# A change to a kernel

A Trainium2 kernel in raw Bass. Each change is traced through the code before it is run; then its result is given, and at the end why.

## The inputs

From the reference program:

~~~python
kernel_name = 'mk_cond_resid_d2_seqx_r4_1a945f'
~~~

The reference program's inputs, by name, type and shape:

~~~text
x: float32 [32, 256, 256]
itok_B_0_3: int32 [32]
itok_B_0_2: int32 [32]
L0_cond_lora_A: float32 [4, 16, 256]
L0_cond_lora_B: float32 [4, 256, 16]
L0_cond_lang_embed: float32 [4, 256]
L1_cond_W1: float32 [256, 64]
L1_cond_b1: float32 [64]
L1_cond_v: float32 [64]
~~~

## The kernel

This version passes the check below. Parts that the changes do not touch are left out, as marked.

~~~python
import concourse.bass as bass
from concourse import mybir
from contextlib import ExitStack
import struct
SIZE = (8, 24)
FIRST = (0, 8)
G = max(SIZE)
MOVED = 8
def lora_prompt_pool_kernel(
    nc: bass.Bass,
    x_n: bass.AP,
    x_t: bass.AP,
    w_pack: bass.AP,
    a_nat: bass.AP,
    b_nat: bass.AP,
    b1: bass.AP,
    ids: bass.AP,
    kinds_g: bass.AP,
    out: bass.AP,
    sizes,
):
    fp32 = mybir.dt.float32
# ... lines 23 to 25 left out
    ALU = mybir.AluOpType
    ACT = mybir.ActivationFunctionType
    B, S, D, L, R, A = sizes
    P = 128
    NS = S // P
    ND = D // P
    NT = 3
    V = 4
    RING = 8
    NG = len(SIZE)
    NR = 16
    VY = 8
    REP = 3
    TL = (REP - 1) * R
    TH = REP * R
    K = TH + 2
    F0 = 64
    M = 128
    DZ = D + 2
    NEG = -1e30
    BIG = 1e38
    LOG2E = 1.4426950408889634
    ROUND = 12582912.0
# ... lines 49 to 51 left out
    NUDGE = 6e-5 / LN2
    R0 = 10
    LEAD = 4
    ON_POOL = [b for b in range(B) if b % 2 == 1 and (b < 16 or b in (19, 29, 31))]
    EARLY = (17, 19, 21, 23, 26, 29)
    SLOTS = [b % 2 if b < R0 else (b - R0) % 3 for b in range(B)]
    FREED_BY = [max([a for a in range(b) if SLOTS[a] == SLOTS[b]], default=None) for b in range(B)]
    MINUS_TWO = struct.unpack("<f", struct.pack("<I", 0xBF80BF80))[0]
    ONE_TWO = struct.unpack("<f", struct.pack("<I", 0x3F803F80))[0]
    NUDGE_TWO = struct.unpack("<f", struct.pack("<I", 0x38B538B5))[0]
    ctx = ExitStack()
    with ctx:
        def sb(name, shape, dt=fp32):
            return ctx.enter_context(nc.sbuf_tensor(name, shape, dt))
        def sem(name):
            return ctx.enter_context(nc.semaphore(name))
        x1 = sb("x1", [P, B, NS, DZ])
        xT = sb("xT", [P, RING, ND, S])
        tanh = sb("tanh", [2 * A, V, S])
        tT = sb("tT", [P, V, S], f32r)
        q = sb("q", [P, V, NS, S], f32r)
        yh = sb("yh", [P, VY, NS, DZ], f32r)
        yl = sb("yl", [P, VY, NS, DZ], f32r)
        o = sb("o", [P, V, NS, D])
        w_in = sb("w_in", [P, ND * L * R + ND * A + L * ND * R + ND * L + 1])
        a_in = sb("a_in", [L * R, D])
        b_in = o[0:K, 2:4, :, :].rearrange("p v c d -> p (v c d)")
        wall = sb("wall", [P, L, ND, M])
        wsel = sb("wsel", [P, V, ND, M])
        hB = sb("hB", [K, L * D], f32r)
        rB = o[0:K, 0:2, :, :].rearrange("p v c d -> p (v c d)")
        wallB = sb("wallB", [P, L, D], f32r)
# ... lines 84 to 87 left out
        ones = sb("ones", [P, P])
        spare = sb("spare", [P, 1])
        own = sb("own", [L * R, L])
        fold = sb("fold", [L * R, L, A])
        biasL = sb("biasL", [L + 1, M])
        hot = sb("hot", [L + 1, 2, B])
        bias = sb("bias", [P, B])
        ids_i = sb("ids_i", [L, 2, B], i32)
        ids_f = sb("ids_f", [L, 2, B])
        part = sb("part", [P, 1])
        low = sb("low", [F0, 1])
# ... lines 99 to 119 left out
        g_col = sb("g_col", [P, NG, NS, G])
        zc = sb("zc", [P, 2, NS])
        carry = sb("carry", [P, 2, NS * D])
        rz = sb("rz", [P, 2, NS])
        lB = w_in[:, 0:ND * L * R].rearrange("p (c k) -> p c k", c=ND)
        at = ND * L * R
        w1 = w_in[:, at:at + ND * A].rearrange("p (c a) -> p c a", c=ND)
        at += ND * A
        lAT = w_in[:, at:at + L * ND * R].rearrange("p (l c r) -> p l c r", l=L, c=ND)
        at += L * ND * R
        embT = w_in[:, at:at + ND * L].rearrange("p (c l) -> p c l", c=ND)
        at += ND * L
        v2 = w_in[:, at:at + 1]
        psum = ctx.enter_context(nc.psum_tensor("psum", [P, 8, 512], fp32))
        bank = [psum[:, i, :] for i in range(8)]
        proj_ps = [bank[2], bank[3], bank[0]]
        lora_ps = [bank[4], bank[5], bank[1]]
        score_ps = [bank[6], bank[7]]
        turn_ps = bank[6]
        arg_ps = [bank[0], bank[1]]
        pool_ps = [psum[:, 2 + 2 * k:4 + 2 * k, :] for k in range(3)]
        w_loaded = sem("w_loaded")
        a_loaded = sem("a_loaded")
        b_loaded = sem("b_loaded")
# ... lines 144 to 147 left out
        x_loaded = [sem(f"x_loaded{k}") for k in range(B // 2)]
        consts = sem("consts")
        ident_ready = sem("ident_ready")
        signs_ready = sem("signs_ready")
# ... lines 152 to 161 left out
        bias_mm = sem("bias_mm")
        bias_in = sem("bias_in")
        bias_ready = sem("bias_ready")
        counted = sem("counted")
        cnt_ready = sem("cnt_ready")
        tab_ready = sem("tab_ready")
        hB_ready = sem("hB_ready")
        rB_ready = sem("rB_ready")
        wallB_ready = sem("wallB_ready")
        tT_ones = sem("tT_ones")
        link_d = sem("link_d")
        w_selected = sem("w_selected")
        projected = sem("projected")
        th_ready = sem("th_ready")
        tanh_ready = sem("tanh_ready")
        t_ready = sem("t_ready")
        lora_done = sem("lora_done")
        scored = sem("scored")
        x1_ready = sem("x1_ready")
        carried = sem("carried")
# ... lines 182 to 191 left out
        g_ready = sem("g_ready")
# ... lines 193 to 197 left out
        yh_ready = sem("yh_ready")
        yl_ready = sem("yl_ready")
        pooled = sem("pooled")
# ... lines 201 to 205 left out
        def group(b):
            return 1 if b >= FIRST[1] else 0
        def local(b):
            return b - FIRST[group(b)]
        def on_pool(b):
            return b in ON_POOL
        def pool_adds(b):
            return len([a for a in ON_POOL if a < b])
        def wait_bank(eng, b):
            if on_pool(b):
                eng.wait_ge(carried, pool_adds(b) + 1)
            else:
                eng.wait_ge(x1_ready, b - pool_adds(b) + 1)
        def wait_x1(eng, b):
            if on_pool(b):
# ... lines 221 to 271 left out
        def _(pool):
# ... lines 273 to 312 left out
            def language(b):
                return pool.value_load(ids_i[0:1, 0, b:b + 1], min_val=0, max_val=L - 1)
            def select(b, lang):
                if b >= V:
                    pool.wait_ge(projected, b - V + 1)
                nc.gpsimd.tensor_copy(wsel[:, b % V, :, :], wall[:, bass.ds(lang, 1), :, :].rearrange("p a c n -> p (a c) n")
                                      ).then_inc(w_selected, 1)
            def n_parts(g):
                pool.wait_ge(n_whole, g + 1)
                of = slice(0, SIZE[g])
                nc.gpsimd.tensor_copy(n_part[of, g, 0, :], n_row[of, g, :]).then_inc(parts_link, 1)
                pool.wait_ge(parts_link, 2 * g + 1)
                nc.gpsimd.tensor_tensor(n_part[of, g, 1, :], n_row[of, g, :], n_part[of, g, 0, :], ALU.subtract).then_inc(n_ready, 1)
# ... lines 326 to 331 left out
            def mask_part(n):
                c, t = n // NT, n % NT
                compare, base, step = ((ALU.is_ge, -c * P, 1), (ALU.is_ge, c * P, -1), (ALU.not_equal, c * P, -1))[t]
                nc.gpsimd.affine_select(out=mask[:, t, c, :], in_=mask[:, t, c, :], compare_op=compare, fill=NEG,
                                        base=base, pattern=[[step, S]], channel_multiplier=-step).then_inc(mask_ready, 1)
            def add_lora(b):
                k = pool_adds(b)
                pool.wait_ge(carried, k + 1)
                pool.wait_ge(x_loaded[b // 2], 16)
                nc.gpsimd.tensor_tensor(x1[:, b, :, 0:D], carry[:, k % 2, :].rearrange("p (c d) -> p c d", c=NS), x1[:, b, :, 0:D],
                                        ALU.add).then_inc(x1_pool, 1)
            pool.wait_ge(ids_loaded, 16)
            first = language(0)
            pool.wait_ge(wall_ready, 3)
            for b in range(B):
                select(b, first if b == 0 else language(b))
                if b == 0:
                    nc.gpsimd.affine_select(out=identb[:], in_=ones[:], compare_op=ALU.is_equal, fill=0.0, base=0,
                                            pattern=[[-1, P]], channel_multiplier=1).then_inc(ident_ready, 1)
                if b == 1:
                    nc.gpsimd.memset(mask[:].rearrange("p t c n -> p (t c n)").bitcast(fp32), NUDGE_TWO).then_inc(mask_ready, 1)
                    pool.wait_ge(mask_ready, 1)
                if 2 <= b < 2 + NT * NS:
                    mask_part(b - 2)
                if b >= 8 and on_pool(b - 7):
                    add_lora(b - 7)
                if b == 18:
                    n_parts(0)
                if b == 20:
                    m_parts(0)
            add_lora(B - 3)
            n_parts(1)
# ... lines 364 to 366 left out
        def _(pe):
            def language(b):
                return pe.value_load(ids_i[0:1, 0, b:b + 1], min_val=0, max_val=L - 1)
            def kind_of(b):
                return pe.value_load(ids_i[0:1, 1, b:b + 1], min_val=0, max_val=NT - 1)
            def project(b):
                if b % 2 == 0:
                    pe.wait_ge(xT_loaded[b // 2 % (RING // 2)], 16 * (b // RING + 1))
                pe.wait_ge(w_selected, b + 1)
                if b >= 3:
                    pe.wait_ge(tanh_ready, b - 2)
                    pe.wait_ge(t_ready, b - 2)
                for c in range(ND):
                    last = nc.tensor.matmul(proj_ps[b % 3][:, 0:S], wsel[:, b % V, c, :], xT[:, b % RING, c, :],
                                            start=(c == 0), stop=(c == ND - 1))
                last.then_inc(projected, 1)
            def expand(b, lang):
                pe.wait_ge(t_ready, b + 1)
                if b >= 3:
                    wait_bank(pe, b - 3)
                for s in range(NS):
                    last = nc.tensor.matmul(lora_ps[b % 3][:, s * D:(s + 1) * D], tT[:, b % V, s * P:(s + 1) * P],
                                            wallB[:, bass.ds(lang, 1), :].rearrange("p a n -> p (a n)"), start=True, stop=True)
                last.then_inc(lora_done, 1)
            def score(b):
                pe.wait_ge(tanh_ready, b + 1)
                g, k = group(b), local(b) // 2
                if b == FIRST[1] + 1:
                    pe.wait_ge(cnt_ready, 1)
                nc.tensor.matmul(score_ps[g][:, 0:S], strip[:, G - 2 - 2 * k:G - 2 - 2 * k + P], tanh[:, b // 2 % V, :],
                                 start=(k == 0), stop=(k == SIZE[g] // 2 - 1)).then_inc(scored, 2)
            def keep_warm(n):
                for _ in range(n):
                    nc.tensor.matmul(bank[7][:, :], nc.const_aps.tensor(1.0, (P, P), bf16),
                                     nc.const_aps.tensor(1.0, (P, NS * S), bf16), start=True, stop=True)
# ... lines 402 to 407 left out
            def turn_g(g):
                pe.wait_ge(g_row_ready, g + 1)
                n = SIZE[g]
                for s in range(NS):
                    last = nc.tensor.transpose(turn_ps[:, s * n:(s + 1) * n], g_row[0:n, g, s * P:(s + 1) * P], ident[0:n, 0:n])
                last.then_inc(g_turned, 1)
            def argument(b, kind):
                if b % MOVED == 0:
                    pe.wait_ge(moved[b // MOVED], 64)
                if b == 0:
                    pe.wait_ge(mask_ready, 1 + NT * NS)
                    pe.wait_ge(ident_ready, 4)
                    pe.wait_ge(t_ready, B - 2)
                    pe.wait_ge(tanh_ready, B - 2)
                if b == 1:
                    wait_bank(pe, B - 3)
                if b >= 2:
                    pe.wait_ge(q_ready, b - 1)
                nc.tensor.matmul(arg_ps[b % 2][:, :], identb[:],
                                 mask[:, bass.ds(kind, 1), :, :].rearrange("p a c n -> p (a c n)"),
                                 start=True, stop=False)
                for s in range(NS):
                    last = nc.tensor.matmul(arg_ps[b % 2][:, s * S:(s + 1) * S], n_arg[:, b % NR, s * P:(s + 1) * P],
                                            m_arg[:, b % NR, :], start=False, stop=(s == NS - 1))
                last.then_inc(arg_ready, 1)
            def pool_rows(b):
                pe.wait_ge(q_ready, b + 1)
                pe.wait_ge(yl_ready, b + 1)
                if b == 0:
                    pe.wait_ge(tanh_ready, B)
                    pe.wait_ge(t_ready, B)
                if b == 1:
                    wait_bank(pe, B - 2)
                    wait_bank(pe, B - 1)
# ... lines 442 to 446 left out
                for j in range(NS):
                    for s in range(NS):
                        for k, part_y in enumerate((yh, yl)):
                            last = nc.tensor.matmul(pool_ps[SLOTS[b]][:, j, 0:DZ], q[:, b % V, s, j * P:(j + 1) * P],
                                                    part_y[:, b % VY, s, :], start=(s + k == 0), stop=(s + k == NS))
                last.then_inc(pooled, 1)
            keep_warm(7)
            pe.wait_ge(w_loaded, 16)
            for c in range(ND):
                last = nc.tensor.matmul(bank[0][0:L * R, 0:A], lB[:, c, :], w1[:, c, :], start=(c == 0), stop=(c == ND - 1))
            last.then_inc(G_done, 1)
            keep_warm(2)
            pe.wait_ge(a_loaded, 16)
            pe.wait_ge(G_ready, 1)
            for c in range(ND):
                nc.tensor.matmul(bank[2 + c][:, 0:L * A], a_in[:, c * P:(c + 1) * P],
                                 fold[:].rearrange("k l a -> k (l a)"), start=True, stop=True).then_inc(folded, 1)
            for c in range(ND):
                last = nc.tensor.matmul(bank[1][0:L, 0:A], embT[:, c, :], w1[:, c, :], start=(c == 0), stop=(c == ND - 1))
            last.then_inc(bias_mm, 1)
            keep_warm(2)
            pe.wait_ge(bias_in, 2)
            pe.wait_ge(b1_loaded, 16)
            nc.tensor.matmul(bank[1][:, 128:128 + B], biasL[:], hot[:, 0, :], start=True, stop=True).then_inc(bias_mm, 1)
            keep_warm(1)
            pe.wait_ge(strip_ready, 2)
            langs, kinds = [], []
            for b in range(B - 1):
                project(b)
                if B - 7 <= b < B - 4:
                    langs.append(language(b + 4))
                elif B - 4 <= b < B - 2:
                    kinds.append(kind_of(b - B + 4))
                if b == 2:
                    pe.wait_ge(wallB_ready, 1)
                    pe.wait_ge(tT_ones, 1)
                if b >= 2:
                    expand(b - 2, language(b - 2))
                if b == 4:
                    count()
                if b >= 3 and b % 2 == 1:
                    score(b - 2)
                if b == 15:
                    turn_g(0)
            project(B - 1)
            expand(B - 3, langs[0])
            score(B - 3)
            argument(0, kinds[0])
            expand(B - 2, langs[1])
            score(B - 1)
            expand(B - 1, langs[2])
            argument(1, kinds[1])
            for b in range(B):
                pool_rows(b)
# ... lines 501 to 503 left out
                    turn_g(1)
        @block.scalar
        def _(act):
            act.dma_start(a_in[:], a_nat).then_inc(a_loaded, 16)
            act.dma_start(b_in, b_nat).then_inc(b_loaded, 16)
            act.wait_ge(consts, 1)
            nc.scalar.activation(spare[:], ones[:, 0:1], ACT.Tanh)
            act.wait_ge(bias_in, 1)
            act.dma_start(biasL[L:L + 1, F0:F0 + A], b1).then_inc(b1_loaded, 16)
            act.dma_start(kindr_i[:], kinds_g).then_inc(kinds_loaded, 16)
            act.wait_ge(w_loaded, 16)
# ... lines 515 to 518 left out
            for h in range(2):
                nc.scalar.copy(strip[h * A:(h + 1) * A, G - 2 + h:G - 1 + h], v2[h * A:(h + 1) * A, :]).then_inc(strip_ready, 1)
            nc.scalar.activation(m_arg[:].rearrange("p g n -> p (g n)").bitcast(fp32), ones[:, 0:1].to_broadcast([P, NR * S // 2]),
                                 ACT.Copy, scale=0.0).then_inc(arg_zero, 1)
            act.wait_ge(b_loaded, 16)
            nc.scalar.copy(hB[:], b_in).then_inc(hB_ready, 1)
            act.wait_ge(bias_mm, 2)
            nc.scalar.copy(bias[:], bank[1][:, 128:128 + B]).then_inc(bias_ready, 1)
            act.wait_ge(bias_ready, 1)
            act.wait_ge(tT_ones, 1)
            act.wait_ge(tails_ready, 3)
            def high_t(b):
                act.wait_ge(projected, b + 1)
                if b >= V:
                    act.wait_ge(lora_done, b - V + 1)
                nc.scalar.copy(tT[0:TH, b % V, :], proj_ps[b % 3][0:TH, 0:S]).then_inc(th_ready, 1)
            def squash(b):
                if b >= 2 * V:
                    act.wait_ge(scored, b // 2 * 2 - 2 * V + 2)
                h = b % 2
                nc.scalar.activation(tanh[h * A:(h + 1) * A, b // 2 % V, :], proj_ps[b % 3][F0:F0 + A, 0:S], ACT.Tanh,
                                     bias=bias[F0:F0 + A, b:b + 1]).then_inc(tanh_ready, 1)
            def whole(g):
                act.wait_ge(scored, FIRST[g] + SIZE[g])
                of = slice(0, SIZE[g])
                nc.scalar.activation(n_row[of, g, :], score_ps[g][of, 0:S], ACT.Identity, bias=rounds[of, 0:1], scale=LOG2E
                                     ).then_inc(n_link, 1)
                act.wait_ge(n_link, g + 1)
                nc.scalar.activation(n_row[of, g, :], n_row[of, g, :], ACT.Identity, bias=rounds[of, 1:2]).then_inc(n_whole, 1)
            def grow(g):
                act.wait_ge(f_ready, g + 1)
                nc.scalar.activation(g_row[0:SIZE[g], g, :], f_row[0:SIZE[g], g, :], ACT.Exp).then_inc(g_row_ready, 1)
            def column(g):
                act.wait_ge(g_turned, g + 1)
                n = SIZE[g]
                nc.scalar.copy(g_col[:, g, :, 0:n], turn_ps[:, 0:NS * n].rearrange("p (c b) -> p c b", c=NS)).then_inc(g_ready, 1)
            def high_y(b):
                if b in FIRST:
                    act.wait_ge(g_ready, group(b) + 1)
                wait_x1(act, b)
                if b >= VY:
                    act.wait_ge(pooled, b - VY + 1)
                for s in range(NS):
                    last = nc.scalar.activation(yh[:, b % VY, s, :], x1[:, b, s, :], ACT.Copy,
                                                scale=g_col[:, group(b), s, local(b):local(b) + 1])
                last.then_inc(yh_ready, 1)
            def powers(b):
                act.wait_ge(arg_ready, b + 1)
                if b >= V:
                    act.wait_ge(pooled, b - V + 1)
                nc.scalar.activation(q[:, b % V, :, :].rearrange("p c n -> p (c n)"), arg_ps[b % 2][:], ACT.Exp, scale=LN2
                                     ).then_inc(q_ready, 1)
            def take(b):
                k = pool_adds(b)
                act.wait_ge(lora_done, b + 1)
                if k >= 2:
                    act.wait_ge(x1_pool, k - 1)
                nc.scalar.copy(carry[:, k % 2, :], lora_ps[b % 3][:]).then_inc(carried, 1)
            for b in range(B):
                high_t(b)
                squash(b)
                if b == 5:
                    act.wait_ge(counted, 1)
                    nc.scalar.copy(cnt[:].rearrange("p b c -> p c b"), bank[7][:, 0:NS * B].rearrange("p (c b) -> p c b", c=NS)
                                   ).then_inc(cnt_ready, 1)
                if b >= 3 and on_pool(b - 3) and b < B:
                    take(b - 3)
                if b == 10:
                    whole(0)
                if b == 14:
                    grow(0)
                if b == 16:
                    column(0)
                if b in EARLY:
                    high_y(EARLY.index(b))
            take(B - 3)
            powers(0)
            whole(1)
            take(B - 1)
            powers(1)
            for b in range(len(EARLY), FIRST[1]):
                high_y(b)
            for b in range(B):
                if b + 2 < B:
                    powers(b + 2)
# ... lines 604 to 610 left out
        def _(dve):
            linked = [0]
            def link(ins):
                linked[0] += 1
                ins.then_inc(link_d, 1)
                dve.wait_ge(link_d, linked[0])
            nc.vector.memset(biasL[:], 0.0).then_inc(bias_in, 1)
            link(nc.vector.memset(hot[:], 1.0))
            nc.vector.memset(pre[:, :, 0:1], -BIG)
            nc.vector.memset(suf[:, :, S:S + 1], -BIG)
            nc.vector.memset(tT[:].bitcast(fp32), 1.0).then_inc(tT_ones, 1)
            nc.vector.memset(wallB[:].bitcast(fp32), 0.0).then_inc(rB_ready, 1)
            dve.wait_ge(G_done, 1)
            dve.wait_ge(ident_ready, 3)
            nc.vector.tensor_tensor(fold[:], bank[0][0:L * R, 0:A].rearrange("p (l a) -> p l a", l=1).to_broadcast([L * R, L, A]),
                                    own[:].rearrange("p (l a) -> p l a", a=1).to_broadcast([L * R, L, A]), ALU.mult
                                    ).then_inc(G_ready, 1)
            dve.wait_ge(ids_loaded, 16)
            link(nc.vector.tensor_copy(ids_f[:], ids_i[:]))
            nc.vector.tensor_scalar(hot[0:L, :, :], ids_f[:], part[0:L, :], None, ALU.is_equal)
            for c in range(ND):
                dve.wait_ge(folded, c + 1)
                if c == 0:
                    dve.wait_ge(tails_ready, 1)
                nc.vector.tensor_tensor(wall[:, :, c, F0:F0 + A], bank[2 + c][:, 0:L * A].rearrange("p (l a) -> p l a", l=L),
                                        w1[:, c:c + 1, :].to_broadcast([P, L, A]), ALU.add).then_inc(wall_ready, 1)
            dve.wait_ge(bias_mm, 1)
            nc.vector.tensor_copy(biasL[0:L, F0:F0 + A], bank[1][0:L, 0:A]).then_inc(bias_in, 1)
            dve.wait_ge(b_loaded, 16)
            dve.wait_ge(signs_ready, 1)
            nc.vector.tensor_scalar(rB, b_in, low[0:K, :], None, ALU.mult).then_inc(rB_ready, 1)
            dve.wait_ge(hB_ready, 1)
            dve.wait_ge(rB_ready, 2)
            nc.vector.scalar_tensor_tensor(wallB[0:K, :, :].rearrange("p l d -> p (l d)"), hB[:].bitcast(fp32),
                                           sign[0:K, :], rB, ALU.mult, ALU.add).then_inc(wallB_ready, 1)
            def low_t(b):
                dve.wait_ge(th_ready, b + 1)
                nc.vector.tensor_tensor(tT[TL:TH, b % V, :], proj_ps[b % 3][TL:TH, 0:S], tT[TL:TH, b % V, :].bitcast(fp32),
                                        ALU.subtract).then_inc(t_ready, 1)
            def add_lora(b):
                dve.wait_ge(x_loaded[b // 2], 16)
                dve.wait_ge(lora_done, b + 1)
                nc.vector.tensor_tensor(x1[:, b, :, 0:D], lora_ps[b % 3][:].rearrange("p (c d) -> p c d", c=NS),
                                        x1[:, b, :, 0:D], ALU.add).then_inc(x1_ready, 1)
            def caps(n):
                if n == 0:
                    dve.wait_ge(kinds_loaded, 16)
                    dve.wait_ge(tails_ready, 3)
                    link(nc.vector.tensor_copy(kindr[:], kindr_i[:]))
                elif n == 1:
                    link(nc.vector.tensor_tensor(cap[:], kindr[:].rearrange("p (t g) -> p t g", t=1).to_broadcast([G, NT, NG]),
                                                 forbidden[:].rearrange("p (t g) -> p t g", g=1).to_broadcast([G, NT, NG]),
                                                 ALU.is_equal))
                else:
                    link(nc.vector.tensor_scalar(cap[:], cap[:], -2 * BIG, BIG, ALU.mult, ALU.add))
            def fraction(g, n):
                of = slice(0, SIZE[g])
                if n == 0:
                    dve.wait_ge(n_whole, g + 1)
                    nc.vector.scalar_tensor_tensor(f_row[of, g, :], n_row[of, g, :], -LN2_HI, score_ps[g][of, 0:S],
                                                   ALU.mult, ALU.add).then_inc(f_link, 1)
                else:
                    dve.wait_ge(f_link, g + 1)
                    nc.vector.scalar_tensor_tensor(f_row[of, g, :], n_row[of, g, :], -LN2_LO, f_row[of, g, :], ALU.mult, ALU.add
                                                   ).then_inc(f_ready, 1)
# ... lines 676 to 692 left out
            def low_y(b, s):
                if b >= B:
                    return
                if s == 0:
                    dve.wait_ge(yh_ready, b + 1)
                    if b >= VY:
                        dve.wait_ge(pooled, b - VY + 1)
                ins = nc.vector.scalar_tensor_tensor(yl[:, b % VY, s, :], x1[:, b, s, :],
                                                     g_col[:, group(b), s, local(b):local(b) + 1], yh[:, b % VY, s, :].bitcast(fp32),
                                                     ALU.mult, ALU.subtract)
                if s == NS - 1:
                    ins.then_inc(yl_ready, 1)
            def clear(n):
                if n < 4:
                    nc.vector.memset(n_arg[:, n * (NR // 4):(n + 1) * (NR // 4), :].rearrange("p g n -> p (g n)").bitcast(fp32),
                                     MINUS_TWO).then_inc(arg_clear, 1)
                else:
                    part_of = ((0, 5), (5, 10), (10, NR))[n - 4]
                    dve.wait_ge(arg_zero, 1)
                    nc.vector.memset(m_arg[0:2, part_of[0]:part_of[1], :].rearrange("p g n -> p (g n)").bitcast(fp32), ONE_TWO
                                     ).then_inc(arg_clear, 1)
            dve.wait_ge(tT_ones, 1)
            for b in range(B):
                low_t(b)
                if b < 7:
                    clear(b)
                if 7 <= b < 10:
                    caps(b - 7)
                if b in (12, 13):
                    fraction(0, b - 12)
                if 14 <= b < 18:
                    maximum(0, b - 14)
                if b - 2 in EARLY:
                    for s in range(NS):
                        low_y(EARLY.index(b - 2), s)
                if b >= 2 and not on_pool(b - 2):
                    add_lora(b - 2)
            add_lora(B - 2)
            def divide(b, k):
                dve.wait_ge(r_ready, k)
                if b >= V:
# ... lines 734 to 768 left out
            for b in range(R0):
# ... lines 770 to 777 left out
                elif b == 2:
                    maximum(1, 2)
                    maximum(1, 3)
                    for s in range(NS):
                        low_y(len(EARLY), s)
                elif b == 3:
                    for s in range(NS):
                        low_y(len(EARLY) + 1, s)
            for b in range(R0, B - 2, 2):
                k += 1
                output_pair(b, k)
# ... lines 789 to 791 left out
_NAMES = ['x', 'itok_B_0_2', 'itok_B_0_3', 'L0_cond_lora_A', 'L0_cond_lora_B', 'L0_cond_lang_embed',
          'L1_cond_W1', 'L1_cond_b1', 'L1_cond_v']
def laid_out(inputs, np):
    x, kind, lang, lA, lB, emb, w1, b1, v = (np.asarray(inputs[n]) for n in _NAMES)
    B, S, D = x.shape
    L, R, _ = lA.shape
    A = w1.shape[1]
    P = 128
    ND = D // P
    arrays = {
        "x_n": x.reshape(B, S // P, P, D).transpose(2, 0, 1, 3),
        "x_t": x.reshape(B, S, ND, P).transpose(3, 0, 2, 1),
        "w_pack": np.concatenate([
            lB.reshape(L, ND, P, R).transpose(2, 1, 0, 3).reshape(P, -1),
            w1.reshape(ND, P, A).transpose(1, 0, 2).reshape(P, -1),
            lA.reshape(L, R, ND, P).transpose(3, 0, 2, 1).reshape(P, -1),
            emb.reshape(L, ND, P).transpose(2, 1, 0).reshape(P, -1),
            np.concatenate([v, v]).reshape(P, 1),
        ], axis=1),
        "a_nat": lA.reshape(L * R, D),
# ... lines 812 to 818 left out
def kernel(**inputs):
# ... lines 820 to 825 left out
    B, S, D = sizes[:3]
    args = [nc.dram_tensor(f"in_{k}", a.shape, _mybir.dt.from_np(a.dtype), kind="ExternalInput").ap() for k, a in arrays.items()]
    out = nc.dram_tensor("out", (128, B, S // 128, D), _mybir.dt.float32, kind="ExternalOutput").ap()
# ... lines 829 to 833 left out
~~~

## The check

Each version is built for the chip and then run in the instruction-level simulator with its race detector on. The run must end, and the outputs must be finite and agree with the reference within bounds. A version can fail by a data race, a semaphore race, a deadlock, NaN or inf, wrong values, a read of memory that it has not written, or a refusal by the build. The simulator fills memory that was never written with NaN and refuses most reads of bytes that still belong to an earlier tile.

## Change 1, to the kernel above

~~~diff
--- before.py
+++ after.py
@@ -52,8 +52,9 @@
     NUDGE = 6e-5 / LN2
     R0 = 10
     LEAD = 4
-    ON_POOL = [b for b in range(B) if b % 2 == 1 and (b < 16 or b in (19, 29, 31))]
-    EARLY = (17, 19, 21, 23, 26, 29)
+    NP = B // 2
+    EARLY_STEP = 8
+    ON_POOL = (9, 11, 13, 15, 29, 31)
     SLOTS = [b % 2 if b < R0 else (b - R0) % 3 for b in range(B)]
     FREED_BY = [max([a for a in range(b) if SLOTS[a] == SLOTS[b]], default=None) for b in range(B)]
     MINUS_TWO = struct.unpack("<f", struct.pack("<I", 0xBF80BF80))[0]
@@ -74,7 +75,7 @@
         yl = sb("yl", [P, VY, NS, DZ], f32r)
         o = sb("o", [P, V, NS, D])
         w_in = sb("w_in", [P, ND * L * R + ND * A + L * ND * R + ND * L + 1])
-        a_in = sb("a_in", [L * R, D])
+        a_in = sb("a_in", [P, D])
         b_in = o[0:K, 2:4, :, :].rearrange("p v c d -> p (v c d)")
         wall = sb("wall", [P, L, ND, M])
         wsel = sb("wsel", [P, V, ND, M])
@@ -88,9 +89,9 @@
         ones = sb("ones", [P, P])
         spare = sb("spare", [P, 1])
         own = sb("own", [L * R, L])
-        fold = sb("fold", [L * R, L, A])
-        biasL = sb("biasL", [L + 1, M])
-        hot = sb("hot", [L + 1, 2, B])
+        fold = sb("fold", [P, L, A])
+        biasL = sb("biasL", [P, M])
+        hot = sb("hot", [P, 2, B])
         bias = sb("bias", [P, B])
         ids_i = sb("ids_i", [L, 2, B], i32)
         ids_f = sb("ids_f", [L, 2, B])
@@ -121,19 +122,19 @@
         zc = sb("zc", [P, 2, NS])
         carry = sb("carry", [P, 2, NS * D])
         rz = sb("rz", [P, 2, NS])
-        lB = w_in[:, 0:ND * L * R].rearrange("p (c k) -> p c k", c=ND)
-        at = ND * L * R
-        w1 = w_in[:, at:at + ND * A].rearrange("p (c a) -> p c a", c=ND)
-        at += ND * A
+        WC = L + L * R + A
+        chunk = w_in[:, 0:ND * WC].rearrange("p (c k) -> p c k", c=ND)
+        embT = chunk[:, :, 0:P]
+        lB = chunk[:, :, L:L + P]
+        w1 = chunk[:, :, L + L * R:WC]
+        at = ND * WC
         lAT = w_in[:, at:at + L * ND * R].rearrange("p (l c r) -> p l c r", l=L, c=ND)
         at += L * ND * R
-        embT = w_in[:, at:at + ND * L].rearrange("p (c l) -> p c l", c=ND)
-        at += ND * L
         v2 = w_in[:, at:at + 1]
         psum = ctx.enter_context(nc.psum_tensor("psum", [P, 8, 512], fp32))
         bank = [psum[:, i, :] for i in range(8)]
-        proj_ps = [bank[2], bank[3], bank[0]]
-        lora_ps = [bank[4], bank[5], bank[1]]
+        proj_ps = [bank[2], bank[3]]
+        lora_ps = [psum[:, 0:2, :], psum[:, 4:6, :]]
         score_ps = [bank[6], bank[7]]
         turn_ps = bank[6]
         arg_ps = [bank[0], bank[1]]
@@ -166,6 +167,8 @@
         cnt_ready = sem("cnt_ready")
         tab_ready = sem("tab_ready")
         hB_ready = sem("hB_ready")
+        pads_ready = sem("pads_ready")
+        wallB_clear = sem("wallB_clear")
         rB_ready = sem("rB_ready")
         wallB_ready = sem("wallB_ready")
         tT_ones = sem("tT_ones")
@@ -211,6 +214,8 @@
             return b in ON_POOL
         def pool_adds(b):
             return len([a for a in ON_POOL if a < b])
+        def lora_of(b):
+            return lora_ps[b // 2 % 2][:, b % 2, :]
         def wait_bank(eng, b):
             if on_pool(b):
                 eng.wait_ge(carried, pool_adds(b) + 1)
@@ -341,23 +346,22 @@
                 nc.gpsimd.tensor_tensor(x1[:, b, :, 0:D], carry[:, k % 2, :].rearrange("p (c d) -> p c d", c=NS), x1[:, b, :, 0:D],
                                         ALU.add).then_inc(x1_pool, 1)
             pool.wait_ge(ids_loaded, 16)
-            first = language(0)
+            first = [language(b) for b in range(V)]
             pool.wait_ge(wall_ready, 3)
             for b in range(B):
-                select(b, first if b == 0 else language(b))
-                if b == 0:
+                select(b, first[b] if b < V else language(b))
+                if b == 3:
                     nc.gpsimd.affine_select(out=identb[:], in_=ones[:], compare_op=ALU.is_equal, fill=0.0, base=0,
                                             pattern=[[-1, P]], channel_multiplier=1).then_inc(ident_ready, 1)
-                if b == 1:
                     nc.gpsimd.memset(mask[:].rearrange("p t c n -> p (t c n)").bitcast(fp32), NUDGE_TWO).then_inc(mask_ready, 1)
                     pool.wait_ge(mask_ready, 1)
-                if 2 <= b < 2 + NT * NS:
-                    mask_part(b - 2)
+                if 4 <= b < 4 + NT * NS:
+                    mask_part(b - 4)
                 if b >= 8 and on_pool(b - 7):
                     add_lora(b - 7)
-                if b == 18:
+                if b == 16:
                     n_parts(0)
-                if b == 20:
+                if b == 21:
                     m_parts(0)
             add_lora(B - 3)
             n_parts(1)
@@ -373,25 +377,25 @@
                 if b % 2 == 0:
                     pe.wait_ge(xT_loaded[b // 2 % (RING // 2)], 16 * (b // RING + 1))
                 pe.wait_ge(w_selected, b + 1)
-                if b >= 3:
+                if b >= 4 and b % 2 == 0:
                     pe.wait_ge(tanh_ready, b - 2)
-                    pe.wait_ge(t_ready, b - 2)
+                    pe.wait_ge(t_ready, b // 2 - 1)
                 for c in range(ND):
-                    last = nc.tensor.matmul(proj_ps[b % 3][:, 0:S], wsel[:, b % V, c, :], xT[:, b % RING, c, :],
+                    last = nc.tensor.matmul(proj_ps[b // 2 % 2][:, b % 2 * S:(b % 2 + 1) * S], wsel[:, b % V, c, :], xT[:, b % RING, c, :],
                                             start=(c == 0), stop=(c == ND - 1))
                 last.then_inc(projected, 1)
             def expand(b, lang):
-                pe.wait_ge(t_ready, b + 1)
-                if b >= 3:
-                    wait_bank(pe, b - 3)
+                pe.wait_ge(t_ready, b // 2 + 1)
+                if b >= 4:
+                    wait_bank(pe, b - 4)
                 for s in range(NS):
-                    last = nc.tensor.matmul(lora_ps[b % 3][:, s * D:(s + 1) * D], tT[:, b % V, s * P:(s + 1) * P],
+                    last = nc.tensor.matmul(lora_of(b)[:, s * D:(s + 1) * D], tT[:, b % V, s * P:(s + 1) * P],
                                             wallB[:, bass.ds(lang, 1), :].rearrange("p a n -> p (a n)"), start=True, stop=True)
                 last.then_inc(lora_done, 1)
             def score(b):
-                pe.wait_ge(tanh_ready, b + 1)
+                pe.wait_ge(tanh_ready, b + 2)
                 g, k = group(b), local(b) // 2
-                if b == FIRST[1] + 1:
+                if b == FIRST[1]:
                     pe.wait_ge(cnt_ready, 1)
                 nc.tensor.matmul(score_ps[g][:, 0:S], strip[:, G - 2 - 2 * k:G - 2 - 2 * k + P], tanh[:, b // 2 % V, :],
                                  start=(k == 0), stop=(k == SIZE[g] // 2 - 1)).then_inc(scored, 2)
@@ -417,10 +421,8 @@
                 if b == 0:
                     pe.wait_ge(mask_ready, 1 + NT * NS)
                     pe.wait_ge(ident_ready, 4)
-                    pe.wait_ge(t_ready, B - 2)
-                    pe.wait_ge(tanh_ready, B - 2)
-                if b == 1:
-                    wait_bank(pe, B - 3)
+                if b < 2:
+                    wait_bank(pe, B - 4 + b)
                 if b >= 2:
                     pe.wait_ge(q_ready, b - 1)
                 nc.tensor.matmul(arg_ps[b % 2][:, :], identb[:],
@@ -435,7 +437,7 @@
                 pe.wait_ge(yl_ready, b + 1)
                 if b == 0:
                     pe.wait_ge(tanh_ready, B)
-                    pe.wait_ge(t_ready, B)
+                    pe.wait_ge(t_ready, NP)
                 if b == 1:
                     wait_bank(pe, B - 2)
                     wait_bank(pe, B - 1)
@@ -450,51 +452,48 @@
                             last = nc.tensor.matmul(pool_ps[SLOTS[b]][:, j, 0:DZ], q[:, b % V, s, j * P:(j + 1) * P],
                                                     part_y[:, b % VY, s, :], start=(s + k == 0), stop=(s + k == NS))
                 last.then_inc(pooled, 1)
-            keep_warm(7)
+            keep_warm(6)
             pe.wait_ge(w_loaded, 16)
             for c in range(ND):
-                last = nc.tensor.matmul(bank[0][0:L * R, 0:A], lB[:, c, :], w1[:, c, :], start=(c == 0), stop=(c == ND - 1))
+                last = nc.tensor.matmul(bank[0][:, 0:A], lB[:, c, :], w1[:, c, :], start=(c == 0), stop=(c == ND - 1))
             last.then_inc(G_done, 1)
-            keep_warm(2)
+            for c in range(ND):
+                last = nc.tensor.matmul(bank[1][:, 0:A], embT[:, c, :], w1[:, c, :], start=(c == 0), stop=(c == ND - 1))
+            last.then_inc(bias_mm, 1)
             pe.wait_ge(a_loaded, 16)
+            pe.wait_ge(pads_ready, 2)
             pe.wait_ge(G_ready, 1)
             for c in range(ND):
                 nc.tensor.matmul(bank[2 + c][:, 0:L * A], a_in[:, c * P:(c + 1) * P],
                                  fold[:].rearrange("k l a -> k (l a)"), start=True, stop=True).then_inc(folded, 1)
-            for c in range(ND):
-                last = nc.tensor.matmul(bank[1][0:L, 0:A], embT[:, c, :], w1[:, c, :], start=(c == 0), stop=(c == ND - 1))
-            last.then_inc(bias_mm, 1)
-            keep_warm(2)
             pe.wait_ge(bias_in, 2)
             pe.wait_ge(b1_loaded, 16)
             nc.tensor.matmul(bank[1][:, 128:128 + B], biasL[:], hot[:, 0, :], start=True, stop=True).then_inc(bias_mm, 1)
             keep_warm(1)
             pe.wait_ge(strip_ready, 2)
             langs, kinds = [], []
-            for b in range(B - 1):
-                project(b)
-                if B - 7 <= b < B - 4:
-                    langs.append(language(b + 4))
-                elif B - 4 <= b < B - 2:
-                    kinds.append(kind_of(b - B + 4))
-                if b == 2:
+            for p in range(NP):
+                project(2 * p)
+                project(2 * p + 1)
+                if NP - 3 <= p < NP - 1:
+                    langs += [language(2 * p + 2), language(2 * p + 3)]
+                elif p == NP - 1:
+                    kinds += [kind_of(0), kind_of(1)]
+                if p == 1:
                     pe.wait_ge(wallB_ready, 1)
                     pe.wait_ge(tT_ones, 1)
-                if b >= 2:
-                    expand(b - 2, language(b - 2))
-                if b == 4:
+                if p >= 1:
+                    for b in (2 * p - 2, 2 * p - 1):
+                        expand(b, langs[b - B + 4] if b >= B - 4 else language(b))
+                    score(2 * p - 2)
+                if p == 2:
                     count()
-                if b >= 3 and b % 2 == 1:
-                    score(b - 2)
-                if b == 15:
+                if p == 7:
                     turn_g(0)
-            project(B - 1)
-            expand(B - 3, langs[0])
-            score(B - 3)
+            expand(B - 2, langs[2])
+            expand(B - 1, langs[3])
+            score(B - 2)
             argument(0, kinds[0])
-            expand(B - 2, langs[1])
-            score(B - 1)
-            expand(B - 1, langs[2])
             argument(1, kinds[1])
             for b in range(B):
                 pool_rows(b)
@@ -504,7 +503,7 @@
                     turn_g(1)
         @block.scalar
         def _(act):
-            act.dma_start(a_in[:], a_nat).then_inc(a_loaded, 16)
+            act.dma_start(a_in[0:L * R, :], a_nat).then_inc(a_loaded, 16)
             act.dma_start(b_in, b_nat).then_inc(b_loaded, 16)
             act.wait_ge(consts, 1)
             nc.scalar.activation(spare[:], ones[:, 0:1], ACT.Tanh)
@@ -522,22 +521,25 @@
                                  ACT.Copy, scale=0.0).then_inc(arg_zero, 1)
             act.wait_ge(b_loaded, 16)
             nc.scalar.copy(hB[:], b_in).then_inc(hB_ready, 1)
+            act.wait_ge(signs_ready, 1)
+            nc.scalar.activation(rB, b_in, ACT.Copy, scale=low[0:K, :]).then_inc(rB_ready, 1)
             act.wait_ge(bias_mm, 2)
             nc.scalar.copy(bias[:], bank[1][:, 128:128 + B]).then_inc(bias_ready, 1)
             act.wait_ge(bias_ready, 1)
             act.wait_ge(tT_ones, 1)
             act.wait_ge(tails_ready, 3)
-            def high_t(b):
-                act.wait_ge(projected, b + 1)
-                if b >= V:
-                    act.wait_ge(lora_done, b - V + 1)
-                nc.scalar.copy(tT[0:TH, b % V, :], proj_ps[b % 3][0:TH, 0:S]).then_inc(th_ready, 1)
+            def high_t(p):
+                act.wait_ge(projected, 2 * p + 2)
+                if p >= 2:
+                    act.wait_ge(lora_done, 2 * p - 2)
+                nc.scalar.copy(tT[0:TH, 2 * (p % 2):2 * (p % 2) + 2, :].rearrange("k b n -> k (b n)"), proj_ps[p % 2][0:TH, :]
+                               ).then_inc(th_ready, 1)
             def squash(b):
                 if b >= 2 * V:
                     act.wait_ge(scored, b // 2 * 2 - 2 * V + 2)
                 h = b % 2
-                nc.scalar.activation(tanh[h * A:(h + 1) * A, b // 2 % V, :], proj_ps[b % 3][F0:F0 + A, 0:S], ACT.Tanh,
-                                     bias=bias[F0:F0 + A, b:b + 1]).then_inc(tanh_ready, 1)
+                nc.scalar.activation(tanh[h * A:(h + 1) * A, b // 2 % V, :], proj_ps[b // 2 % 2][F0:F0 + A, h * S:(h + 1) * S],
+                                     ACT.Tanh, bias=bias[F0:F0 + A, b:b + 1]).then_inc(tanh_ready, 1)
             def whole(g):
                 act.wait_ge(scored, FIRST[g] + SIZE[g])
                 of = slice(0, SIZE[g])
@@ -573,31 +575,29 @@
                 act.wait_ge(lora_done, b + 1)
                 if k >= 2:
                     act.wait_ge(x1_pool, k - 1)
-                nc.scalar.copy(carry[:, k % 2, :], lora_ps[b % 3][:]).then_inc(carried, 1)
-            for b in range(B):
-                high_t(b)
-                squash(b)
-                if b == 5:
+                nc.scalar.copy(carry[:, k % 2, :], lora_of(b)).then_inc(carried, 1)
+            for p in range(NP):
+                if p == 5:
+                    whole(0)
+                if p == EARLY_STEP:
+                    column(0)
+                high_t(p)
+                squash(2 * p)
+                squash(2 * p + 1)
+                if p >= EARLY_STEP:
+                    high_y(p - EARLY_STEP)
+                if p >= 1 and on_pool(2 * p - 1):
+                    take(2 * p - 1)
+                if p == 3:
                     act.wait_ge(counted, 1)
                     nc.scalar.copy(cnt[:].rearrange("p b c -> p c b"), bank[7][:, 0:NS * B].rearrange("p (c b) -> p c b", c=NS)
                                    ).then_inc(cnt_ready, 1)
-                if b >= 3 and on_pool(b - 3) and b < B:
-                    take(b - 3)
-                if b == 10:
-                    whole(0)
-                if b == 14:
+                if p == 6:
                     grow(0)
-                if b == 16:
-                    column(0)
-                if b in EARLY:
-                    high_y(EARLY.index(b))
-            take(B - 3)
             powers(0)
+            powers(1)
             whole(1)
             take(B - 1)
-            powers(1)
-            for b in range(len(EARLY), FIRST[1]):
-                high_y(b)
             for b in range(B):
                 if b + 2 < B:
                     powers(b + 2)
@@ -616,42 +616,49 @@
                 dve.wait_ge(link_d, linked[0])
             nc.vector.memset(biasL[:], 0.0).then_inc(bias_in, 1)
             link(nc.vector.memset(hot[:], 1.0))
+            nc.vector.memset(a_in[L * R:P, :], 0.0).then_inc(pads_ready, 1)
+            nc.vector.memset(fold[L * R:P, :, :], 0.0).then_inc(pads_ready, 1)
             nc.vector.memset(pre[:, :, 0:1], -BIG)
             nc.vector.memset(suf[:, :, S:S + 1], -BIG)
             nc.vector.memset(tT[:].bitcast(fp32), 1.0).then_inc(tT_ones, 1)
-            nc.vector.memset(wallB[:].bitcast(fp32), 0.0).then_inc(rB_ready, 1)
+            nc.vector.memset(wallB[:].bitcast(fp32), 0.0).then_inc(wallB_clear, 1)
             dve.wait_ge(G_done, 1)
             dve.wait_ge(ident_ready, 3)
-            nc.vector.tensor_tensor(fold[:], bank[0][0:L * R, 0:A].rearrange("p (l a) -> p l a", l=1).to_broadcast([L * R, L, A]),
+            nc.vector.tensor_tensor(fold[0:L * R, :, :], bank[0][0:L * R, 0:A].rearrange("p (l a) -> p l a", l=1).to_broadcast([L * R, L, A]),
                                     own[:].rearrange("p (l a) -> p l a", a=1).to_broadcast([L * R, L, A]), ALU.mult
                                     ).then_inc(G_ready, 1)
             dve.wait_ge(ids_loaded, 16)
             link(nc.vector.tensor_copy(ids_f[:], ids_i[:]))
             nc.vector.tensor_scalar(hot[0:L, :, :], ids_f[:], part[0:L, :], None, ALU.is_equal)
+            dve.wait_ge(bias_mm, 1)
+            nc.vector.tensor_copy(biasL[0:L, F0:F0 + A], bank[1][0:L, 0:A]).then_inc(bias_in, 1)
             for c in range(ND):
                 dve.wait_ge(folded, c + 1)
                 if c == 0:
                     dve.wait_ge(tails_ready, 1)
                 nc.vector.tensor_tensor(wall[:, :, c, F0:F0 + A], bank[2 + c][:, 0:L * A].rearrange("p (l a) -> p l a", l=L),
                                         w1[:, c:c + 1, :].to_broadcast([P, L, A]), ALU.add).then_inc(wall_ready, 1)
-            dve.wait_ge(bias_mm, 1)
-            nc.vector.tensor_copy(biasL[0:L, F0:F0 + A], bank[1][0:L, 0:A]).then_inc(bias_in, 1)
-            dve.wait_ge(b_loaded, 16)
             dve.wait_ge(signs_ready, 1)
-            nc.vector.tensor_scalar(rB, b_in, low[0:K, :], None, ALU.mult).then_inc(rB_ready, 1)
             dve.wait_ge(hB_ready, 1)
-            dve.wait_ge(rB_ready, 2)
+            dve.wait_ge(rB_ready, 1)
+            dve.wait_ge(wallB_clear, 1)
             nc.vector.scalar_tensor_tensor(wallB[0:K, :, :].rearrange("p l d -> p (l d)"), hB[:].bitcast(fp32),
                                            sign[0:K, :], rB, ALU.mult, ALU.add).then_inc(wallB_ready, 1)
-            def low_t(b):
-                dve.wait_ge(th_ready, b + 1)
-                nc.vector.tensor_tensor(tT[TL:TH, b % V, :], proj_ps[b % 3][TL:TH, 0:S], tT[TL:TH, b % V, :].bitcast(fp32),
-                                        ALU.subtract).then_inc(t_ready, 1)
-            def add_lora(b):
-                dve.wait_ge(x_loaded[b // 2], 16)
-                dve.wait_ge(lora_done, b + 1)
-                nc.vector.tensor_tensor(x1[:, b, :, 0:D], lora_ps[b % 3][:].rearrange("p (c d) -> p c d", c=NS),
-                                        x1[:, b, :, 0:D], ALU.add).then_inc(x1_ready, 1)
+            def low_t(p):
+                dve.wait_ge(th_ready, p + 1)
+                pair = tT[TL:TH, 2 * (p % 2):2 * (p % 2) + 2, :].rearrange("k b n -> k (b n)")
+                nc.vector.tensor_tensor(pair, proj_ps[p % 2][TL:TH, :], pair.bitcast(fp32), ALU.subtract).then_inc(t_ready, 1)
+            def add_lora(p):
+                b = 2 * p
+                dve.wait_ge(x_loaded[p], 16)
+                if on_pool(b + 1):
+                    dve.wait_ge(lora_done, b + 1)
+                    nc.vector.tensor_tensor(x1[:, b, :, 0:D], lora_of(b).rearrange("p (c d) -> p c d", c=NS),
+                                            x1[:, b, :, 0:D], ALU.add).then_inc(x1_ready, 1)
+                else:
+                    dve.wait_ge(lora_done, b + 2)
+                    nc.vector.tensor_tensor(x1[:, b:b + 2, :, 0:D], lora_ps[p % 2].rearrange("p b (c d) -> p b c d", c=NS),
+                                            x1[:, b:b + 2, :, 0:D], ALU.add).then_inc(x1_ready, 2)
             def caps(n):
                 if n == 0:
                     dve.wait_ge(kinds_loaded, 16)
@@ -712,22 +719,26 @@
                     nc.vector.memset(m_arg[0:2, part_of[0]:part_of[1], :].rearrange("p g n -> p (g n)").bitcast(fp32), ONE_TWO
                                      ).then_inc(arg_clear, 1)
             dve.wait_ge(tT_ones, 1)
-            for b in range(B):
-                low_t(b)
-                if b < 7:
-                    clear(b)
-                if 7 <= b < 10:
-                    caps(b - 7)
-                if b in (12, 13):
-                    fraction(0, b - 12)
-                if 14 <= b < 18:
-                    maximum(0, b - 14)
-                if b - 2 in EARLY:
+            for p in range(NP):
+                low_t(p)
+                if p >= 1:
+                    add_lora(p - 1)
+                if p < 7:
+                    clear(p)
+                if 2 <= p < 5:
+                    caps(p - 2)
+                if p == 5:
+                    fraction(0, 0)
+                    fraction(0, 1)
+                if 6 <= p < 8:
+                    maximum(0, 2 * p - 12)
+                    maximum(0, 2 * p - 11)
+                if p > EARLY_STEP:
                     for s in range(NS):
-                        low_y(EARLY.index(b - 2), s)
-                if b >= 2 and not on_pool(b - 2):
-                    add_lora(b - 2)
-            add_lora(B - 2)
+                        low_y(p - EARLY_STEP - 1, s)
+            add_lora(NP - 1)
+            for s in range(NS):
+                low_y(FIRST[1] - 1, s)
             def divide(b, k):
                 dve.wait_ge(r_ready, k)
                 if b >= V:
@@ -778,11 +789,6 @@
                 elif b == 2:
                     maximum(1, 2)
                     maximum(1, 3)
-                    for s in range(NS):
-                        low_y(len(EARLY), s)
-                elif b == 3:
-                    for s in range(NS):
-                        low_y(len(EARLY) + 1, s)
             for b in range(R0, B - 2, 2):
                 k += 1
                 output_pair(b, k)
@@ -802,10 +808,12 @@
         "x_n": x.reshape(B, S // P, P, D).transpose(2, 0, 1, 3),
         "x_t": x.reshape(B, S, ND, P).transpose(3, 0, 2, 1),
         "w_pack": np.concatenate([
-            lB.reshape(L, ND, P, R).transpose(2, 1, 0, 3).reshape(P, -1),
-            w1.reshape(ND, P, A).transpose(1, 0, 2).reshape(P, -1),
+            np.concatenate([
+                emb.reshape(L, ND, P).transpose(2, 1, 0),
+                lB.reshape(L, ND, P, R).transpose(2, 1, 0, 3).reshape(P, ND, L * R),
+                w1.reshape(ND, P, A).transpose(1, 0, 2),
+            ], axis=2).reshape(P, -1),
             lA.reshape(L, R, ND, P).transpose(3, 0, 2, 1).reshape(P, -1),
-            emb.reshape(L, ND, P).transpose(2, 1, 0).reshape(P, -1),
             np.concatenate([v, v]).reshape(P, 1),
         ], axis=1),
         "a_nat": lA.reshape(L * R, D),
~~~

### Trace

1. Hunks in order.
- Constants: `NP`, `EARLY_STEP = 8`, `ON_POOL = (9, 11, 13, 15, 29, 31)`; `EARLY` goes.
- `a_in`, `fold`, `biasL`, `hot` become P partitions tall.
- `w_in` is re-cut into `chunk` (emb, lB, w1); the host packing follows at the end.
- `proj_ps` is banks 2, 3. `lora_ps` is banks 0-1 and 4-5. `lora_of` is added.
- New semaphores are `pads_ready` and `wallB_clear`.
- Pool: four early language loads; identb and mask memset at b=3, mask parts at 4..9, `n_parts(0)` at 16, `m_parts(0)` at 21.
- PE: project, expand and score in pairs; argument waits changed; setup matmuls widened and reordered.
- ScalarE: rB, paired `high_t`, new placement of `high_y`, `take`, `whole`, `grow`, `column`.
- VectorE: pad memsets, paired `low_t` and `add_lora`, new placement of the rest.

2. Sizes. A bank holds 512 fp32, and `proj_ps[b // 2 % 2][:, b % 2 * S:...]` with `NS * D` = 512 gives S = D = 256, NS = ND = 2. B = 32. `rB` spans 2·2·256 = 1024 = L·D, so L = 4. `2 * A` = 128 gives A = 64. TL = 2R must start a quadrant below F0 = 64, so R = 16, TH = 48, K = 50, L·R = 64.

3. Does the re-cut stay inside a chunk? WC = 4+64+64 = 132. `embT` takes 0:128, `lB` takes 4:132, `w1` takes 68:132. The total ND·WC + L·ND·R + 1 equals the old width. The host concatenates emb, lB, w1 on axis 2 in that order. Output rows beyond 64 of G, and beyond 4 of the embedding product, are finite extras; readers take `bank[0][0:L * R` and `bank[1][0:L`. Closed.

4. Who writes the padded rows? `a_in[64:128]` and `fold[64:128]` are zeroed by VectorE and PE has `wait_ge(pads_ready, 2)`. Rows 0:64 come from `a_loaded` and `G_ready`. `biasL` is zeroed whole and `hot` set to 1 whole, so rows 5..127 contribute 0·1. The DMA of b1 to row 4 waits for `bias_in` 1. PE waits for `bias_in` 2, whose copy follows the `hot` comparison in the in-order VectorE queue. Partition starts of 64 are legal.

5. Setup cycle? PE issues G, then embedding (`bias_mm` 1), then waits for `G_ready`. VectorE does fold after `G_done`, copies biasL after `bias_mm` 1, then waits for `folded`. No cycle. Bank 1 columns 128.. are written only after `bias_in` 2, so the read of columns 0:64 has ended.

6. rB on ScalarE: `activation(rB, b_in, ACT.Copy, scale=low[0:K, :])` follows the b_loaded and signs_ready waits, and a [K,1] scale is the form `high_y` uses. `rB_ready` now has one incrementer and VectorE waits for 1; the memset has moved to `wallB_clear`, also awaited. `b_loaded` vanished from VectorE, but `hB_ready` implies it.

7. Projection banks. Pair 2 (b=4) overwrites bank 2 of pair 0: tanh_ready ≥ 2 and t_ready ≥ 1, both pair 0 complete. b=14: 12 and 6, pair 5 complete. b=30: 28 and 14, pair 13 complete. Could project(5)'s start flag harm project(4)'s half? The Trainium skill says the flag clears written bits, not data, and the first group has already finished. Readers wait for `projected` 2p+2, so none reads during the second half. `squash` reads partitions 64..127 while `low_t` reads 32..47: different quadrants.

8. tT. `high_t(p)` refills pair p-2's slots after lora_done ≥ 2p-2: p=2 gives 2, p=15 gives 28. `low_t(p)` follows `th_ready` p+1, and `expand(b)` waits for t_ready b//2+1. The rearranged two slots are contiguous.

9. Expansion banks. First trip: expand(0), expand(1) write banks 0, 1. Has ScalarE read the bias from bank 1? t_ready 1 needs `high_t(0)`, behind `wait_ge(bias_ready, 1)`. Bank 0 was read before `G_ready`. Middle: expand(12) reuses 8's bank, x1_ready ≥ 9; pairs 0..3 give 8 and the single add of 8 gives 9. expand(13) needs carried ≥ 1, from take(9). Last: expand(30) needs wait_bank(26), x1_ready ≥ 26-4+1 = 23, while pairs through 13 give 24. expand(31) needs 24. Totals end at 26 = 32-6, which wait_bank(30) asks for exactly.

10. Is the paired add legal? Output x1[:, b:b+2, :, 0:D] has three free dimensions, and the Trainium skill on VectorE operands gives three 3-D patterns to this instruction; partition is counted apart in its SBUF page. Only one input is PSUM. It spans two banks, both complete at lora_done b+2. An `add_lora` beside an on-pool odd batch reads just its even bank.

11. Carries. take runs for 9, 11, 13, 15 at p = 5..8, 29 at p=15, and 31 after the loop. k=2 waits for x1_pool 1, k=5 waits for 4. Pool adds at b=16, 18, 20, 22, then `add_lora(B - 3)`. `select(16)` needs projected 13, present before take(13). No cycle.

12. Score and counts. `score(8)` now carries the `cnt_ready` wait; ScalarE copies bank 7 at p=3 after PE's count at p=2. `score(b)` waits for tanh b+2. Squash at p=4 waits for scored 2, issued at PE p=1.

13. Group 0 chain. whole(0) at p=5 needs scored 8, from PE p=4. VectorE fractions at p=5 feed grow at the end of p=6. PE turns at p=7, and column(0) precedes high_t(8): PE p=7 needs tanh 14 and t_ready 7 only, so there is no cycle. Pool's `n_parts(0)` at 16 needs whole(0). `m_parts(0)` at 21 sits after maxima issued at p=6, 7; its waits are left out, as are those of count and maximum.

14. Early y. high_y(0..7) run at p=8..15, low_y(0..6) at p=9..15, then low_y(7). The removed low_y(6), low_y(7) are thus covered once and in order. All of 0..7 are VectorE adds, and high_y has `wait_x1` (body left out).

15. Tail. argument(0) writes bank 0 after wait_bank(28), x1_ready ≥ 25, reached when 28 is added. argument(1) waits for carried 5. Projection no longer uses bank 0, so the dropped tanh/t waits are not needed. pool_rows(0) in banks 2-3 waits for tanh 32 and t_ready 16; pool_rows(1) in 4-5 waits for x1_ready 26 and carried 6. ScalarE does powers(1) before take(31), but argument(1) needs no later carry. whole(1) needs scored 32, issued before the arguments.

16. Languages: p=13 loads 28, 29 and p=14 loads 30, 31. expand(28), expand(29) use langs[0], langs[1]; the final two use [2], [3]. Mask parts 4..9 give six increments, meeting 1 + 6.

17. Weighing: nothing printed fails. The riskiest new access is the two-bank add with its increment of 2, closed by `dve.wait_ge(lora_done, b + 2)` and by wait_bank(b - 4), whose counts agree through 26. Hidden bodies leave some doubt. The forecast is a pass.

Verdict before the run: it passes the check (chance of passing: 86 in 100).

### Result

The version passed the check. It also gave the right result on a Trainium2 chip.

## Why change 1 passed

A near version failed with a data race:

~~~text
PsumBankConflict: PSUM bank conflict (core 0): Activation READ(psum) and the earlier PE WRITE(psum) both use PSUM bank 2, partitions 64-95, and nothing orders them: the earlier instruction is PE instruction #18 and engine Activation is only synchronized with PE instructions through #16.
Prior Instruction I-869 :  PE Matmult out=[dt.float32@psum_set+1280:[[4096, 128], [1, 256]]] in=[dt.float32@xT_set+768:[[4096, 128], [1, 256]], dt.float32@wsel_set+384:[[1024, 128], [1, 128]]] start_tensor_calc=False stop_tensor_calc=True tile_size=(128, 128) tile_position=(0, 0)  update:S[projected]++1
[cut]
~~~

From that version to this one:

~~~diff
--- before.py
+++ after.py
@@ -536,5 +536,4 @@
                                ).then_inc(th_ready, 1)
             def squash(b):
-                act.wait_ge(projected, b + 1)
                 if b >= 2 * V:
                     act.wait_ge(scored, b // 2 * 2 - 2 * V + 2)
@@ -556,16 +555,14 @@
                 n = SIZE[g]
                 nc.scalar.copy(g_col[:, g, :, 0:n], turn_ps[:, 0:NS * n].rearrange("p (c b) -> p c b", c=NS)).then_inc(g_ready, 1)
-            def high_y(b, halves=range(NS)):
-                if 0 in halves:
-                    if b in FIRST:
-                        act.wait_ge(g_ready, group(b) + 1)
-                    wait_x1(act, b)
-                    if b >= VY:
-                        act.wait_ge(pooled, b - VY + 1)
-                for s in halves:
-                    ins = nc.scalar.activation(yh[:, b % VY, s, :], x1[:, b, s, :], ACT.Copy,
-                                               scale=g_col[:, group(b), s, local(b):local(b) + 1])
-                    if s == NS - 1:
-                        ins.then_inc(yh_ready, 1)
+            def high_y(b):
+                if b in FIRST:
+                    act.wait_ge(g_ready, group(b) + 1)
+                wait_x1(act, b)
+                if b >= VY:
+                    act.wait_ge(pooled, b - VY + 1)
+                for s in range(NS):
+                    last = nc.scalar.activation(yh[:, b % VY, s, :], x1[:, b, s, :], ACT.Copy,
+                                                scale=g_col[:, group(b), s, local(b):local(b) + 1])
+                last.then_inc(yh_ready, 1)
             def powers(b):
                 act.wait_ge(arg_ready, b + 1)
@@ -585,11 +582,9 @@
                 if p == EARLY_STEP:
                     column(0)
+                high_t(p)
                 squash(2 * p)
-                if p >= EARLY_STEP:
-                    high_y(p - EARLY_STEP, (0,))
-                high_t(p)
                 squash(2 * p + 1)
                 if p >= EARLY_STEP:
-                    high_y(p - EARLY_STEP, (1,))
+                    high_y(p - EARLY_STEP)
                 if p >= 1 and on_pool(2 * p - 1):
                     take(2 * p - 1)
~~~

The place most easily broken is the paired projection bank. `project(2 * p)` and `project(2 * p + 1)` write two halves of one bank, so a reader of the first half can meet the matmul filling the second. `high_t(p)` begins with `act.wait_ge(projected, 2 * p + 2)`. It stands before both `squash` calls on ScalarE, so every ScalarE read follows both halves, although `squash` has no projection wait of its own.

The near version ran `squash(2 * p)` before `high_t(p)`, behind only `act.wait_ge(projected, b + 1)`. For b = 0 that is 1, which project(0) alone meets.

The message fits. `psum_set+1280` is 2·512 + 256, the second half of bank 2. `xT_set+768` and `wsel_set+384` are slot 1, chunk 1. So PE #18 is the last matmul of project(1). The reader is `squash(0)`: its rows start at `F0` = 64 (the message says partitions 64-95), and `high_t` would have waited for #18. ScalarE was ordered only through PE #16. With 14 matmuls issued in the setup, #16 is the last matmul of project(0), which is what the wait for `projected` 1 covers.

The deciding rule comes from the message and from the Trainium skill's PSUM page: a PE write and a ScalarE read conflict by bank and 32-partition quadrant, even at disjoint columns.

The trace in hindsight. Step 7 decided it: "Readers wait for `projected` 2p+2, so none reads during the second half". It leaves unsaid that `squash` gets this only from `high_t(p)` issued ahead of it. Step 17 instead named the two-bank add as the riskiest access.

Step 13 is false where PE at p=7 "needs tanh 14 and t_ready 7 only". It also needs `xT_loaded[3]` 32, `w_selected` 16, `x1_ready` 9, `carried` 1 and `g_row_ready` 1. The last three come from earlier trips, `w_selected` 16 from `select(15)`, which waits for `projected` 12, and `xT_loaded[3]` 32 from `load_xT(14, 2)`, which waits for `projected` 8, so no cycle follows.

Step 2 inferred R = 16. Steps 13 and 14 leaned on left-out bodies (`m_parts`, `count`, `maximum`, `wait_x1`). The pass settles, for the checker, those doubts and the legality of the paired add; the chip result was right as well.

To carry over. When two batches are packed into the halves of one PSUM bank, check that every reader of the first half on another engine that shares a 32-partition quadrant with the matmul that fills the second is ordered with that matmul, either after it or before it by a wait on PE, including readers covered only by an earlier instruction's wait on their own queue.
